# A change to a kernel

A Trainium2 kernel in raw Bass for eight cores. Each change is traced through the code before it is run; then its result is given, and at the end why.

## The kernel

This version passes the check below. Parts that the changes do not touch are left out, as marked.

~~~python
from contextlib import ExitStack
import concourse.bass as bass
import numpy as np
from concourse import mybir
F32 = mybir.dt.float32
F32R = mybir.dt.float32r
I32 = mybir.dt.int32
U8 = mybir.dt.uint8
ACT = mybir.ActivationFunctionType
ALU = mybir.AluOpType
AX = mybir.AxisListType
P = 128
NCORES = 8
NB, NT, NCTX = 16 // NCORES, 256, 64
TOK, CTX = NB * NT, NB * NCTX
TILES = TOK // P
H0, C0 = 16, 8
H1, C1 = 8, 64
INNER = H1 * C1
KEYS = NT + NCTX
# ... lines 21 to 25 left out
LN_EPS = 1e-5
# ... lines 27 to 34 left out
class Layer:
# ... lines 36 to 43 left out
        self.units = -(-self.hidden // P)
# ... lines 45 to 63 left out
    def at(self, u):
# ... lines 65 to 73 left out
L0 = Layer("f0", E0, F0, E0, K0, 2)
L1 = Layer("f1", E1 + 1, F1, E1, K1, 3)
SEL_AT = {L0.name: 0, L1.name: len(L0.patterns) * P}
SEL_COLS = (len(L0.patterns) + len(L1.patterns)) * P
SEL_ROWS = P
WA_COLS = 3 * INNER
def pieces(cols, step):
    return [(at, min(step, cols - at)) for at in range(0, cols, step)]
def by_units(L, n):
# ... lines 83 to 89 stand in the diff
    cos = np.repeat(np.cos(t), 2, axis=1)
    sin = np.repeat(np.sin(t), 2, axis=1)
    sin[:, ::2] *= -1.0
    cos, sin = (np.tile(a, (1, H0)).T.astype(np.float32) for a in (cos, sin))
    scale = np.float32(C0 ** -0.5)
    rope = np.concatenate([cos[:, :NCTX], sin[:, :NCTX], cos[:, QPOS:] * scale, sin[:, QPOS:] * scale], 1)
    eye = np.eye(P, dtype=np.float32)
# ... lines 97 to 102 left out
    for L in (L0, L1):
# ... lines 104 to 116 left out
    both = lambda v: np.tile(v, P // C1)
# ... lines 118 to 133 left out
    n1 = lambda n: cat9(a[f"L1_ffn_Ws{n}"], a[f"L1_ffn_W{n}"]).transpose(0, 2, 1)
# ... lines 135 to 153 left out
def build(nc, ins, out):
    ctx = ExitStack()
    ds = bass.ds
    with ctx:
        def sb(name, shape, dt=F32, scope=ctx):
            return scope.enter_context(nc.sbuf_tensor(name, shape, dt))
        def sem(name):
            return ctx.enter_context(nc.semaphore(name))
        x = sb("x_res", [P, TILES, P])
        eye = sb("eye", [P, P])
# ... lines 164 to 170 left out
        stat, mv = sb("stat", [P, TILES, 6]), sb("mv", [P, TILES, 2])
        rs, nmr = sb("rs", [P, 3, TILES]), sb("nmr", [P, TILES])
        xn = sb("xn", [P, TILES, P])
        ctx_hi, ctx_lo = (sb(n, [P, CTX], F32R) for n in ("ctx_hi", "ctx_lo"))
# ... lines 175 to 181 left out
        wa_raw, wa_lo, wa_hi = split_weights("wa", WA_COLS, ctx)
        w1_raw, w1_lo, w1_hi = split_weights("w1", L1.cols, ctx)
        scope_b = ExitStack()
        xs_hi, xs_lo = (sb(n, [P, TOK], F32R, scope=scope_b) for n in ("xs_hi", "xs_lo"))
# ... lines 186 to 197 stand in the diff
        ctxr = sb("ctxr", [P, P], scope=scope_a)
        ctx_stat, ctx_mv = sb("ctx_stat", [P, 6], scope=scope_a), sb("ctx_mv", [P, 2], scope=scope_a)
# ... lines 200 to 214 left out
        om_rows = sb("om_rows", [P, NB, P], scope=scope_a)
        oT = sb("oT", [P, NB, P], scope=scope_a)
# ... lines 217 to 223 stand in the diff
        sq = sb("sq", [P, 2, INNER], scope=scope_c)
        ss = sb("ss", [P, 2 * TILES + 1, H1], scope=scope_c)
        rqb = sb("rqb", [P, 3, (2 * TILES + 1) * H1], scope=scope_c)
        qcT = sb("qcT", [P, NB, 4, NT], scope=scope_c)
        kcT = sb("kcT", [P, NB, 4, KEYS], scope=scope_c)
        sc = sb("sc", [P, 3, 4, KEYS], scope=scope_c)
# ... lines 230 to 235 stand in the diff
        lno = sb("lno", [P, 2, P], scope=scope_c)
        scope_c.close()
        bank = [ctx.enter_context(nc.psum_tensor(f"bank{i}", [P, 512], F32)) for i in range(8)]
# ... lines 239 to 241 left out
        def col(name):
            k = FIRST["cols"][0] + COLS.index(name)
            return first[:, k:k + 1]
# ... lines 245 to 251 left out
        ctx_loaded, ctxT_loaded, eye_loaded, xq_loaded, xr_loaded, wqk_loaded, wvo_loaded, first_loaded, later_loaded, \
            line_loaded, late_loaded, sel_loaded, stored = (sem(n) for n in (
                "ctx_loaded", "ctxT_loaded", "eye_loaded", "xq_loaded", "xr_loaded", "wqk_loaded", "wvo_loaded",
                "first_loaded", "later_loaded", "line_loaded", "late_loaded", "sel_loaded", "stored"))
        w0_loaded = [sem(f"w0_loaded_{i}") for i in range(len(W0_PIECES))]
        wa_loaded = [sem(f"wa_loaded_{i}") for i in range(len(WA_PIECES))]
        w1_loaded = [sem(f"w1_loaded_{i}") for i in range(len(W1_PIECES))]
        w0_hi_made, wa_hi_made, w1_hi_made = sem("w0_hi_made"), sem("wa_hi_made"), sem("w1_hi_made")
        w0_lo_made, wa_lo_made, w1_lo_made = (sem(n) for n in ("w0_lo_made", "wa_lo_made", "w1_lo_made"))
        rw_ready, gate_ready, own = sem("rw_ready"), sem("gate_ready"), sem("dve_own")
        a_k, a_mctx, a_mean, a_om, a_xq, a_t, a_xqT, a_qp, a_vp, a_barred, a_q, a_vbd, a_s, a_sm, a_exp, \
            a_pt, a_pT0, a_pT1, a_sum, a_pv, a_ou, a_oT, a_y, a_nmr, a_rows, pool_own, a_zero, a_ctxdup, a_eye_r, a_bv, a_line, \
            a_bias = (sem(n) for n in (
# ... lines 265 to 267 left out
                "a_row_means", "a_early_rows", "pool_own", "a_zero", "a_ctxdup", "a_eye_r", "a_value_bias", "a_line",
                "a_bias"))
# ... lines 270 to 278 stand in the diff
            "c_pT1", "c_pT2", "c_pv", "c_oT", "c_y", "c_y_read", "c_x"))
        class FfnSems:
# ... lines 281 to 306 stand in the diff
            if w[0] == "o":
# ... lines 308 to 319 stand in the diff
        block = ctx.enter_context(nc.Block())
        @block.sync
        def _(sp):
# ... lines 323 to 331 left out
            for n, (at, width) in enumerate(W0_PIECES):
                sp.dma_start(w0_raw[:, at:at + width], ins["w0"][:, at:at + width]).then_inc(w0_loaded[n], 16)
            sp.dma_start(wo1[:, :, :], ins["wo1"]).then_inc(late_loaded, 16)
            for n, (at, width) in enumerate(WA_PIECES):
                sp.dma_start(wa_raw[:, at:at + width], ins["wa"][:, at:at + width]).then_inc(wa_loaded[n], 16)
# ... lines 337 to 344 left out
        def _(pool):
# ... lines 346 to 348 left out
            def w1_lo_part(u):
                pool.wait_ge(w1_hi_made, u + 1)
                lo_part(w1_raw, w1_hi, w1_lo, L1.at(u), L1.unit_cols(u)).then_inc(w1_lo_made, 1)
# ... lines 352 to 382 left out
            for r0, c0, n in ((0, 0, E0), (2 * E0, E0, E1)):
                ins_ = pool.tensor_tensor(rw_r[:, r0 + n:r0 + 2 * n], rw[:, c0:c0 + n],
# ... lines 385 to 394 left out
            pool.wait_ge(S_OF[L0.name].rows, 1)
            for u in range(W0_EARLY, W0_EARLY + W0_NEXT):
                w0_lo_part(u)
            pool.wait_ge(S_OF[L0.name].gates, 1)
            for u in range(W0_EARLY + W0_NEXT, L0.units):
                w0_lo_part(u)
            for n in range(len(WA_PIECES)):
                wa_lo_part(n)
            for u in range(L0.units):
# ... lines 404 to 414 stand in the diff
                for u in rest[m * len(rest) // SLOTS:(m + 1) * len(rest) // SLOTS]:
                    w1_lo_part(u)
            for u in range(L1.units):
                h_low(L1, u)
        @block.tensor
        def _(pe):
            def keep_clock_up(n, spare=wo1[:, :, :], to=0, parts=4):
                for _ in range(n):
                    pe.matmul(bank[to][:, 0:parts * P], eye[:, :], spare[:, 0:parts, :].rearrange("p a b -> p (a b)"),
                              start=True, stop=True)
            def pass_a():
# ... lines 426 to 479 left out
                for k, done in ((0, a_pT0), (1, a_pT1)):
                    pe.wait_ge(done, 1)
# ... lines 482 to 492 left out
                pe.wait_ge(a_ou, 1)
                pe.wait_ge(a_oT, 1)
# ... lines 495 to 506 stand in the diff
                    pe.wait_ge(S.x_lo, 1)
                    r0 = 0 if L is L0 else 2 * E0
                    for t in range(TILES):
                        o, part = t * 2 * L.E, slice(t * P, (t + 1) * P)
# ... lines 511 to 515 left out
                def up(u):
                    w = L.width[u]
                    if u >= len(A_BANKS):
                        pe.wait_ge(S.silu, u - len(A_BANKS) + 1)
                    if u >= len(B_BANKS):
                        pe.wait_ge(S.h, u - len(B_BANKS) + 1)
# ... lines 522 to 551 left out
                for u in range(L.units):
# ... lines 553 to 561 left out
                    for p in L.spreads_at(u):
# ... lines 563 to 568 left out
                        at = SEL_AT[L.name] + p * P
                        pe.matmul(bank[G_BANKS[p % 2]][:, :], sel[:, at:at + P], gT[:, :], start=True,
# ... lines 571 to 594 stand in the diff
                    pe.wait_ge(c_o, 4 * b + 4)
                    for t in range(2):
                        for g in range(4):
                            mm = pe.matmul(to[:, t * P:(t + 1) * P], ocT[:, b, g, t * P:(t + 1) * P], wo1[:, g, :],
                                           start=(g == 0), stop=(g == 3))
                    mm.then_inc(c_y, 1)
                    return
                if w[0] == "tc":
                    pe.wait_ge(c_kcn, 1)
                    for k in range(4):
# ... lines 605 to 613 stand in the diff
                            mm = pe.transpose(to[:, k * NT + t * P:k * NT + (t + 1) * P],
                                              from_[:, 2 * b + t, (c + k) * P:(c + k + 1) * P], eye[:, :])
                mm.then_inc(c_turned, 1)
            def c_scores(m, t):
                b, g = divmod(m, 4)
                pe.wait_ge(c_tq, TQ.index(("tq", b, g // 2 * 2)) + 1)
                pe.wait_ge(c_tk, TK.index(("tk", b, g // 2 * 2)) + 1)
                if m + t > 0:
                    pe.wait_ge(c_sm, 4 * m + 2 * t)
                for half in range(2):
                    part = slice(64 * half, 64 * half + 64)
                    pe.matmul(bank[half][:, 0:KEYS], qcT[part, b, g, t * P:(t + 1) * P], kcT[part, b, g, :],
                              start=True, stop=True).then_inc(c_s, 1)
            def c_turn_p(m, kt):
                b = m // 4
                if kt == 0:
# ... lines 630 to 635 stand in the diff
                    t, half = divmod(it, 2)
                    to = half * NT + t * P
                    mm = pe.transpose(bank[PT_BANKS[kt]][0:r, to:to + P], sc[:, m % 3, it, at:at + r], eye[:, :])
                mm.then_inc(c_pt, 1)
            def c_values(m):
# ... lines 641 to 646 stand in the diff
                for kt in range(3):
                    k0, k1 = (0, P) if kt < 2 else (NCTX * b, NCTX * (b + 1))
                    for half in range(2):
                        c0 = (2 * g + half) * C1
                        v = v32[:, 2 * b + kt, c0:c0 + C1] if kt < 2 else vc32[k0:k1, c0:c0 + C1]
                        mm = pe.matmul(bank[4][64 * half:64 * half + 64, 0:NT], v,
# ... lines 653 to 672 stand in the diff
                        c_work(w)
                    if m + AHEAD < SLOTS:
                        c_scores(m + AHEAD, 0)
# ... lines 676 to 682 left out
                for w in END:
                    c_work(w)
            pass_a()
            keep_clock_up(4, wA[:, 0:4, :])
# ... lines 687 to 694 stand in the diff
        @block.scalar
        def _(act):
            def hi_part(raw, hi, at, width):
                return act.copy(hi[:, at:at + width], raw[:, at:at + width])
            def w0_hi_part(u):
                act.wait_ge(w0_loaded[u // W0_UNITS], 16)
                hi_part(w0_raw, w0_hi, L0.at(u), L0.unit_cols(u)).then_inc(w0_hi_made, 1)
            def w1_hi_part(u):
                act.wait_ge(w1_loaded[u // W1_UNITS], 16)
                hi_part(w1_raw, w1_hi, L1.at(u), L1.unit_cols(u)).then_inc(w1_hi_made, 1)
            def pass_a():
# ... lines 706 to 708 left out
                act.dma_start(eye[:, :], ins["eye"]).then_inc(eye_loaded, 16)
# ... lines 710 to 712 left out
                for d in range(2):
                    ins_ = act.copy(ctxdup[:, :, d, :], ctxT[:, :].rearrange("p (b j) -> p b j", b=NB))
# ... lines 715 to 726 left out
                act.activation(ctx32[:, :], bank[6][:, 256:256 + CTX], ACT.Identity, scale=col("ln_x_w"),
                               bias=col("ln_x_b")).then_inc(c_c32, 1)
                act.wait_ge(a_mean, 2)
                act.copy(om_rows[:, :, :], omT[:, :].unsqueeze(2).to_broadcast([P, NB, P])).then_inc(a_om, 1)
                act.wait_ge(c_c32, 1)
                act.copy(ctx_hi[:, :], ctx32[:, :]).then_inc(c_chi, 1)
                for g in range(4):
                    part = slice(4 * g, 4 * g + 4)
                    act.wait_ge(a_sm, g + 1)
                    act.activation(pr[:, part, :], sm[:, part, :], ACT.Exp).then_inc(a_exp, 1)
# ... lines 737 to 739 left out
                act.copy(pT[:, 0:4, :].rearrange("p a b -> p (a b)"), bank[5][:, :]).then_inc(a_pT0, 1)
                act.copy(oT[:, :, 0:P - NCTX], omT[:, :].unsqueeze(2).to_broadcast([P, NB, P - NCTX])).then_inc(a_ou, 1)
                for u in range(hi_early + 3, L0.units):
                    w0_hi_part(u)
                act.wait_ge(a_nmr, 1)
                for t in (0, 2):
# ... lines 746 to 757 stand in the diff
                    w = L.width[u]
                    act.wait_ge(S.up, u + 1)
                    if u >= 2:
                        act.wait_ge(S.h, u - 1)
                    act.activation(act_t[0:w, u % 2, :], bank[A_BANKS[u % 2]][0:w, :], ACT.Silu).then_inc(S.silu, 1)
                def h_high(u):
# ... lines 764 to 767 left out
                    if u >= HS_BUFS:
                        act.wait_ge(S.down, u - HS_BUFS + 1)
                    act.copy(h_hi[0:w, u % HS_BUFS, :], h32[0:w, u % H_BUFS, :]).then_inc(S.hi, 1)
                act.wait_ge(S.turned, 1)
                act.copy(xs_hi[:, :], bank[X_BANK][:, :]).then_inc(S.x_hi, 1)
                if L is L0:
                    for n, piece in enumerate(WA_PIECES):
                        act.wait_ge(wa_loaded[n], 16)
                        hi_part(wa_raw, wa_hi, *piece).then_inc(wa_hi_made, 1)
                act.wait_ge(S.shifted, 1)
                act.activation(gex[:, :, 0:E], lgd[:, :, 0:E], ACT.Exp).then_inc(S.gate_exp, 1)
                for u in range(L.units):
                    silu(u)
                    if u == GATES_IN:
                        act.wait_ge(S.gates_turned, 1)
                        act.copy(gT[:, :], bank[X_BANK][:, :]).then_inc(S.gT, 1)
# ... lines 784 to 786 left out
                    if L is L0:
                        for v in (2 * u - 2, 2 * u - 1):
                            if 0 <= v < L1.units:
                                w1_hi_part(v)
                for v in range(L.units):
# ... lines 792 to 805 stand in the diff
                    _, kind, t = w
                    act.wait_ge(c_proj, PROJECTED.index(w) + 1)
# ... lines 808 to 818 stand in the diff
                _, b, c = w
                act.wait_ge(c_turned, TURNS.index(w) + 1)
                if w[0] == "tq":
                    act.copy(qcT[:, b, c:c + 2, :].rearrange("p a b -> p (a b)"), from_[:, :]).then_inc(c_tq, 1)
                elif w[0] == "tc":
                    for k in range(NB):
                        ins_ = act.activation(kcT[:, k, :, NT:KEYS],
                                              from_[:, :].rearrange("p (c j) -> p c j", c=4)[:, :, k * NCTX:(k + 1) * NCTX],
                                              ACT.Copy, scale=qks[:, 0:1])
                    ins_.then_inc(c_tk, 1)
                else:
                    act.activation(kcT[:, b, c:c + 2, 0:NT], from_[:, :].rearrange("p (c j) -> p c j", c=2), ACT.Copy,
                                   scale=qks[:, 0:1]).then_inc(c_tk, 1)
            def c_exps(m, t):
# ... lines 833 to 835 left out
                for it in (2 * t, 2 * t + 1):
                    s_ = sc[:, m % 3, it, :]
                    at = (1 + 4 * b + t) * H1 + 2 * g + it % 2
                    ins_ = act.activation(s_, s_, ACT.Exp, scale=rqb[:, 1, at:at + 1], bias=small[:, 1, it:it + 1],
                                          accum_out=small[:, 2, it:it + 1])
                ins_.then_inc(c_exp, 1)
            def c_p_in(m):
# ... lines 843 to 846 left out
                act.copy(pcT[:, m % 2, 0, :], bank[PT_BANKS[0]][:, :]).then_inc(c_p0, 1)
                if m >= MIDDLE_BY_ACT:
                    act.wait_ge(c_pt, 3 * m + 2)
                    act.copy(pcT[:, m % 2, 1, :], bank[PT_BANKS[1]][:, :]).then_inc(c_p1, 1)
                act.wait_ge(c_pt, 3 * m + 3)
                part = slice(NCTX * b, NCTX * (b + 1))
                act.copy(pcT[part, m % 2, 2, :], bank[PT_BANKS[2]][part, :]).then_inc(c_p2, 1)
            def c_o_in(m):
                b, g = divmod(m, 4)
                act.wait_ge(c_pv, m + 1)
# ... lines 857 to 866 stand in the diff
                    c_work(RAMP[t])
                    c_exps(1, t)
# ... lines 869 to 885 left out
        def _(dve):
            done = [0]
            def link(ins_):
# ... lines 889 to 900 stand in the diff
                link(dve.tensor_tensor(s, s, a, ALU.mult))
                link(dve.scalar_tensor_tensor(out=s, in0=s, scalar=-10.0 / 3.0, in1=s, op0=ALU.add, op1=ALU.mult))
                link(dve.scalar_tensor_tensor(out=y, in0=s, scalar=5.0, in1=y, op0=ALU.add, op1=ALU.mult))
                link(dve.scalar_tensor_tensor(out=s, in0=y, scalar=-0.5 * f ** 3, in1=y, op0=ALU.mult, op1=ALU.mult))
                link(dve.tensor_tensor(s, s, a, ALU.mult))
                link(dve.scalar_tensor_tensor(out=y, in0=s, scalar=1.5 * f, in1=y, op0=ALU.add, op1=ALU.mult))
                return y
            def tile(t):
                return x[:, t, :]
            def row_stats(tiles):
                for t in tiles:
                    ins_ = dve.bn_stats(stat[:, t, :], tile(t))
                link(ins_)
                for t in tiles:
                    ins_ = dve.bn_aggr(mv[:, t, :], stat[:, t, :])
                link(ins_)
            def rows_in(tiles, mul=1.0, add=LN_EPS):
                some = range(TILES)[tiles]
                r = rsqrt(mv[:, tiles, 1], len(some), mul, add)
                for i, t in enumerate(some):
                    ins_ = dve.tensor_scalar(xn[:, t, :], tile(t), mv[:, t, 0:1], r[:, i:i + 1], ALU.subtract, ALU.mult)
                return ins_
# ... lines 923 to 1003 left out
            def ffn(L):
# ... lines 1005 to 1037 left out
                def hidden(u):
# ... lines 1039 to 1044 left out
                    if L.pattern[u] is None:
                        ins_ = dve.scalar_tensor_tensor(out=h, in0=a, scalar=tg[0:w, L.g:L.g + 1], in1=b,
                                                        op0=ALU.mult, op1=ALU.mult)
                    else:
                        ins_ = dve.tensor_tensor(h, a, b, ALU.mult)
                    ins_.then_inc(S.h, 1)
                def gate(u):
# ... lines 1052 to 1055 left out
                    dve.wait_ge(S.spread, p + 1)
                    dve.wait_ge(S.h, u + 1)
# ... lines 1058 to 1063 stand in the diff
                route()
                for u in range(L.units):
                    hidden(u)
# ... lines 1067 to 1077 stand in the diff
                    dve.tensor_scalar(key_row[:, b, NT:KEYS], kmask[:, b, :], 1.0, -NEG / 2, ALU.subtract, ALU.mult)
# ... lines 1079 to 1085 stand in the diff
            def c_work(w):
                if w[0] == "p" and w[1] != "v":
# ... lines 1088 to 1105 stand in the diff
                small = smalls[m % 3]
                if m >= 3:
                    dve.wait_ge(c_pt, 3 * (m - 2))
                for half in range(2):
                    it = 2 * t + half
                    dve.wait_ge(c_s, 4 * m + it + 1)
                    dve.tensor_tensor_reduce(sc[:, m % 3, it, :], bank[half][:, 0:KEYS], key_row[:, b, :], 1.0, NEG,
                                             ALU.add, ALU.max, small[:, 0, it:it + 1]).then_inc(c_sm, 1)
                dve.wait_ge(c_sm, 4 * m + 2 * t + 2)
                r = rqb[:, 1, :].rearrange("p (j h) -> p j h", h=H1)[:, 1 + 4 * b + t, 2 * g:2 * g + 2]
                dve.scalar_tensor_tensor(out=small[:, 1, 2 * t:2 * t + 2], in0=small[:, 0, 2 * t:2 * t + 2],
                                         scalar=-1.0, in1=r, op0=ALU.mult, op1=ALU.mult).then_inc(c_nb, 1)
            def c_reciprocals(m, t):
                small = smalls[m % 3]
                part = slice(2 * t, 2 * t + 2)
                dve.wait_ge(c_exp, 2 * m + t + 1)
                dve.reciprocal(small[:, 3, part], small[:, 2, part]).then_inc(c_rd, 1)
# ... lines 1123 to 1127 left out
            def c_y_stats(b):
                y = bank_of(("o", b, 0))
                xs = x[:, 2 * b:2 * b + 2, :]
                dve.tensor_tensor(xs, xs, wide(lno[:, 1, :], 2), ALU.add)
                dve.wait_ge(c_y, b + 1)
                for t in range(2):
                    ins_ = dve.bn_stats(c_stat[:, t, :], y[:, t * P:(t + 1) * P])
                link(ins_)
                for t in range(2):
                    ins_ = dve.bn_aggr(c_mv[:, t, :], c_stat[:, t, :])
                link(ins_)
                for t in range(2):
                    ins_ = dve.scalar_tensor_tensor(out=yn[:, t, :], in0=y[:, t * P:(t + 1) * P],
                                                    scalar=c_mv[:, t, 0:1], in1=lno[:, 0, :],
                                                    op0=ALU.subtract, op1=ALU.mult)
                ins_.then_inc(c_yd, 1)
            def c_add(b):
                r = rsqrt(c_mv[:, :, 1], 2)
                dve.wait_ge(c_yd, b + 1)
                for t in range(2):
                    ins_ = dve.scalar_tensor_tensor(out=tile(2 * b + t), in0=yn[:, t, :], scalar=r[:, t:t + 1],
                                                    in1=tile(2 * b + t), op0=ALU.mult, op1=ALU.add)
# ... lines 1150 to 1173 stand in the diff
                c_reciprocals(1, 0)
                c_reciprocals(1, 1)
# ... lines 1176 to 1198 left out
                c_add(1)
            pass_a()
# ... lines 1201 to 1206 stand in the diff
    from concourse.bass_utils import run_bass_kernel_spmd as run
    host = {k: np.asarray(v) for k, v in inputs.items()}
# ... lines 1209 to 1217 left out
~~~

## The check

Each version is built for the chip and then run in the instruction-level simulator with its race detector on. The run must end, and the outputs must be finite and agree with the reference within bounds. A version can fail by a data race, a semaphore race, a deadlock, NaN or inf, wrong values, a read of memory that it has not written, or a refusal by the build. The simulator fills memory that was never written with NaN and refuses most reads of bytes that still belong to an earlier tile.

## Change 1, to the kernel above

~~~diff
--- before.py
+++ after.py
@@ -83,7 +83,7 @@
     return [(L.at(u), sum(L.unit_cols(v) for v in range(u, min(u + n, L.units)))) for u in range(0, L.units, n)]
 W0_UNITS, W1_UNITS = 2, 3
 W0_PIECES, WA_PIECES, W1_PIECES = by_units(L0, W0_UNITS), pieces(WA_COLS, WA_COLS // 2), by_units(L1, W1_UNITS)
-W0_EARLY, W0_NEXT, W1_IN_L0 = 10, 2, 5
+W0_EARLY, W0_NEXT, W1_IN_L0, W1_IN_START = 10, 2, 5, 4
 def constants():
     inv = (1.0 / np.float32(10000.0) ** (np.arange(0, C0, 2, dtype=np.float32) / C0)).astype(np.float32)
     t = np.arange(NT, dtype=np.float32)[:, None] * inv[None, :]
@@ -186,12 +186,12 @@
         act_t = sb("act_t", [P, 2, TOK], scope=scope_b)
         h32 = sb("h32", [P, H_BUFS, TOK], scope=scope_b)
         h_hi, h_lo = (sb(n, [P, HS_BUFS, TOK], F32R, scope=scope_b) for n in ("h_hi", "h_lo"))
-        acc = sb("acc", [P, TOK], scope=scope_b)
         lg, lgd, gex = (sb(n, [P, TILES, E1], scope=scope_b) for n in ("lg", "lgd", "gex"))
         ghot = sb("ghot", [P, TILES, L1.gates], scope=scope_b)
         gred = sb("gred", [P, 3, TILES], scope=scope_b)
         cmp_gt, cmp_eq = (sb(n, [P, TILES, E1 * E1], scope=scope_b) for n in ("cmp_gt", "cmp_eq"))
         gT = sb("gT", [P, TOK], F32R, scope=scope_b)
+        acc = sb("acc", [P, TOK], scope=scope_b)
         w0_raw, w0_lo, w0_hi = split_weights("w0", L0.cols, scope_b)
         scope_b.close()
         scope_a = ExitStack()
@@ -217,7 +217,6 @@
         scope_a.close()
         scope_c = ExitStack()
         kc32, vc32 = (sb(n, [P, INNER], scope=scope_c) for n in ("kc32", "vc32"))
-        key_row = sb("key_row", [P, NB, KEYS], scope=scope_c)
         lat32 = sb("lat32", [P, TOK], scope=scope_c)
         kv_hi, kv_lo = (sb(n, [P, TOK], F32R, scope=scope_c) for n in ("kv_hi", "kv_lo"))
         q32, k32, v32 = (sb(n, [P, TILES, INNER], scope=scope_c) for n in ("q32", "k32", "v32"))
@@ -230,6 +229,7 @@
         smalls = [sb(f"small{i}", [P, 4, 4], scope=scope_c) for i in range(3)]
         pcT = sb("pcT", [P, 2, 3, 512], scope=scope_c)
         ocT = sb("ocT", [P, NB, 4, NT], scope=scope_c)
+        key_row = sb("key_row", [P, NB, KEYS], scope=scope_c)
         yn = sb("yn", [P, 2, P], scope=scope_c)
         c_stat, c_mv = sb("c_stat", [P, 2, 6], scope=scope_c), sb("c_mv", [P, 2, 2], scope=scope_c)
         qks = sb("qks", [P, 1], scope=scope_c)
@@ -270,9 +270,9 @@
         c_csq, c_cn, c_ct, c_c32, c_chi, c_clo, c_kvc, c_kc, c_vc = (sem(n) for n in (
             "c_ctx_squares", "c_ctx_rows", "c_ctx_turned", "c_ctx32", "c_ctx_hi", "c_ctx_lo", "c_ctx_products", "c_ctx_keys",
             "c_ctx_values"))
-        c_setup, c_xn, c_t, c_lat32, c_hi, c_lo, c_proj, c_qk, c_sq, c_ss, c_v, c_rq, c_kcn, c_kn, c_turned, c_tq, c_tk = (
+        c_xn, c_t, c_hi, c_lo, c_proj, c_qk, c_sq, c_ss, c_v, c_rq, c_kcn, c_kn, c_turned, c_tq, c_tk = (
             sem(n) for n in (
-                "c_setup", "c_rows", "c_rows_turned", "c_lat32", "c_kv_hi", "c_kv_lo", "c_projected", "c_qk_read",
+                "c_rows", "c_rows_turned", "c_kv_hi", "c_kv_lo", "c_projected", "c_qk_read",
                 "c_squares", "c_sums", "c_values_read", "c_norms", "c_ctx_keys_normed", "c_keys_normed", "c_qk_turned", "c_qT", "c_kT"))
         c_s, c_sm, c_nb, c_exp, c_rd, c_pn, c_pt, c_p0, c_p1, c_p2, c_pv, c_o, c_y, c_yd, c_x = (sem(n) for n in (
             "c_scores", "c_masked", "c_bias", "c_exp", "c_sum_reciprocals", "c_p_normed", "c_p_turned", "c_pT0",
@@ -281,26 +281,33 @@
             def __init__(self, L):
                 self.rows, self.turned, self.x_hi, self.x_lo, self.logits, self.shifted, self.gate_exp, self.gates, \
                     self.gates_turned, self.gT, self.up, self.silu, self.h, self.gated, self.hi, self.lo, self.down, \
-                    self.spread, self.y_read, self.y_turned, self.x = (sem(f"{L.name}_{n}") for n in (
+                    self.spread, self.y_read, self.y_read_1, self.y_turned, self.x = (sem(f"{L.name}_{n}") for n in (
                         "rows", "turned", "x_hi", "x_lo", "logits", "shifted", "gate_exp", "gates", "gates_turned",
                         "gT", "up", "silu", "h", "gated", "hi", "lo", "down", "spread", "y_read",
-                        "y_turned", "x"))
+                        "y_read_1", "y_turned", "x"))
         S_OF = {L0.name: FfnSems(L0), L1.name: FfnSems(L1)}
         A_BANKS, B_BANKS, Y_BANK, X_BANK = (0, 1), (2, 3, 6), 4, 7
         G_BANKS = (5, X_BANK)
-        START = [("p", "q", 0), ("p", "q", 1), ("p", "k", 0), ("p", "k", 1), ("tq", 0, 0), ("tq", 0, 2),
-                 ("p", "v", 0), ("p", "v", 1), ("p", "k", 2), ("p", "k", 3), ("tc", 0, 0), ("tk", 0, 0), ("tk", 0, 2)]
-        RAMP = [("p", "q", 2), ("p", "q", 3)]
-        BESIDE_SLOT = {0: ([], [("tq", 1, 0), ("tq", 1, 2)]),
-                       1: ([("p", "v", 2), ("p", "v", 3)], [("tk", 1, 0), ("tk", 1, 2)]),
+        Y_TURNED = (X_BANK, 5)
+        C_BANKS = (A_BANKS[L0.units % 2], B_BANKS[(L0.units - 3) % 3])
+        START = [("p", "k", 0), ("p", "k", 1), ("p", "q", 0), ("p", "q", 1), ("tc", 0, 0), ("p", "v", 0), ("p", "v", 1),
+                 ("tq", 0, 0), ("tq", 0, 2), ("tk", 0, 0), ("tk", 0, 2)]
+        START_BANK = dict(zip(START, (5, 2, 6, 4, 1, 0, 3, 6, 4, 7, 5)))
+        RAMP = [("p", "k", 2), ("p", "k", 3)]
+        BESIDE_SLOT = {0: ([], [("p", "q", 2), ("p", "q", 3)]),
+                       1: ([], [("tq", 1, 0), ("tq", 1, 2)]),
+                       2: ([("tk", 1, 0)], [("tk", 1, 2)]),
+                       3: ([("p", "v", 2), ("p", "v", 3)], []),
                        4: ([], [("o", 0, 0)])}
         END = [("o", 1, 0)]
-        WORK = START + RAMP + [w for both in BESIDE_SLOT.values() for part in both for w in part] + END
+        REST = RAMP + [w for both in BESIDE_SLOT.values() for part in both for w in part] + END
+        WORK = START + REST
         QK_TILES = [w for w in WORK if w[0] == "p" and w[1] != "v"]
         V_TILES = [w for w in WORK if w[0] == "p" and w[1] == "v"]
         TQ, TK = [w for w in WORK if w[0] == "tq"], [w for w in WORK if w[0] in ("tc", "tk")]
         TURNS = [w for w in WORK if w[0] in ("tq", "tc", "tk")]
         PROJECTED = [w for w in WORK if w[0] == "p"]
+        KEPT = [w for w in QK_TILES if w[1] == "q" or w in REST]
         def read_of(w):
             if w[0] == "p":
                 return (c_v, V_TILES.index(w) + 1) if w[1] == "v" else (c_sq, QK_TILES.index(w) + 1)
@@ -308,12 +315,13 @@
                 return c_yd, w[1] + 1
             return (c_tq, TQ.index(w) + 1) if w[0] == "tq" else (c_tk, TK.index(w) + 1)
         def bank_of(w):
-            return bank[5 + WORK.index(w) % 2]
+            return bank[START_BANK[w] if w in START else 6 - REST.index(w) % 2]
         def sum_at(kind, t):
             return 1 + 4 * (t // 2) + 2 * (kind == "k") + t % 2
         SLOTS = NB * 4
         AHEAD = 2
         PT_BANKS = (2, 3, 7)
+        N_BANKS = (7, 4)
         MIDDLE_BY_ACT = SLOTS - 2
         def beside(m):
             return BESIDE_SLOT.get(m, ([], []))
@@ -404,11 +412,17 @@
                 h_low(L0, u)
                 if u >= L0.units - W1_IN_L0:
                     w1_lo_part(u - L0.units + W1_IN_L0)
-            rest = list(range(W1_IN_L0, L1.units))
+            rest = list(range(W1_IN_L0 + W1_IN_START, L1.units))
             pool.wait_ge(c_rq, 1)
+            pool.wait_ge(c_kc, 1)
+            pool.wait_ge(c_lo, 1)
             keys = kc32[:, :].rearrange("p (h c) -> p h c", h=H1)
             pool.tensor_tensor(keys, keys, rqb[:, 1, 0:H1].unsqueeze(2).to_broadcast([P, H1, C1]), ALU.mult)\
                 .then_inc(c_kcn, 1)
+            for u in range(W1_IN_L0, W1_IN_L0 + W1_IN_START):
+                if u == W1_IN_L0 + 2:
+                    pool.wait_ge(c_rq, 2)
+                w1_lo_part(u)
             for m in range(SLOTS):
                 for t in range(2):
                     p_normed(m, t)
@@ -495,12 +509,12 @@
                 for b in range(NB):
                     mm = pe.matmul(bank[2][:, b * P:(b + 1) * P], oT[:, b, :], wA[:, 5, :], start=True, stop=True)
                 mm.then_inc(a_y, 1)
-            def c_context():
-                pe.wait_ge(wa_lo_made, len(WA_PIECES))
-                for to, w0 in ((bank[1], INNER), (bank[2], 2 * INNER)):
-                    for q, (xt, wt) in enumerate(((ctx_hi, wa_hi), (ctx_hi, wa_lo), (ctx_lo, wa_hi))):
-                        mm = pe.matmul(to[:, :], xt[:, :], wt[:, w0:w0 + INNER], start=(q == 0), stop=(q == 2))
-                    mm.then_inc(c_kvc, 1)
+            def c_context(n):
+                to, w0 = ((bank[C_BANKS[0]], INNER), (bank[C_BANKS[1]], 2 * INNER))[n]
+                pe.wait_ge(*((S_OF[L0.name].silu, L0.units - 1), (S_OF[L0.name].h, L0.units - 2))[n])
+                for q, (xt, wt) in enumerate(((ctx_hi, wa_hi), (ctx_hi, wa_lo), (ctx_lo, wa_hi))):
+                    mm = pe.matmul(to[:, :], xt[:, :], wt[:, w0:w0 + INNER], start=(q == 0), stop=(q == 2))
+                mm.then_inc(c_kvc, 1)
             def ffn(L, w_hi, w_lo, split_done):
                 S, G = S_OF[L.name], L.gates
                 def logits():
@@ -571,24 +585,36 @@
                                   stop=True).then_inc(S.spread, 1)
                 for v in range(L.units):
                     if L.down_slot(v) >= L.units:
+                        if L is L0 and v >= L.units - 2:
+                            c_context(v - L.units + 2)
                         down(v)
-                pe.wait_ge(S.y_read, 1)
-                for t in range(TILES):
-                    mm = pe.transpose(bank[X_BANK][:, t * P:(t + 1) * P], acc[:, t * P:(t + 1) * P], eye[:, :])
-                mm.then_inc(S.y_turned, 1)
+                for b, read in enumerate((S.y_read, S.y_read_1)):
+                    pe.wait_ge(read, 1)
+                    for t in range(2):
+                        a = b * NT + t * P
+                        mm = pe.transpose(bank[Y_TURNED[b]][:, t * P:(t + 1) * P], acc[:, a:a + P], eye[:, :])
+                    mm.then_inc(S.y_turned, 1)
             def c_work(w):
-                n, to = WORK.index(w), bank_of(w)
-                if n >= 2:
-                    pe.wait_ge(*read_of(WORK[n - 2]))
+                to = bank_of(w)
+                if w in REST:
+                    n = REST.index(w)
+                    pe.wait_ge(*(read_of(REST[n - 2]) if n >= 2 else ((c_tq, 1), (c_tk, 3))[n]))
+                else:
+                    free = {("p", "k", 0): (S_OF[L0.name].x, NB), ("p", "v", 0): (c_kc, 1), ("p", "v", 1): (c_vc, 1)}
+                    if w in free:
+                        pe.wait_ge(*free[w])
                 if w[0] == "p":
                     _, kind, t = w
                     w0 = {"q": 0, "k": INNER, "v": 2 * INNER}[kind]
                     hi, lo = kv_hi[:, t * P:(t + 1) * P], kv_lo[:, t * P:(t + 1) * P]
+                    if w in RAMP:
+                        pe.wait_ge(c_lo, 2)
                     for q, (xt, wt) in enumerate(((hi, wa_hi), (hi, wa_lo), (lo, wa_hi))):
-                        if n == 0 and q == 2:
-                            pe.wait_ge(c_lo, 1)
+                        if q == 2 and w in START[:2]:
+                            continue
                         mm = pe.matmul(to[:, :], xt, wt[:, w0:w0 + INNER], start=(q == 0), stop=(q == 2))
-                    mm.then_inc(c_proj, 1)
+                    if w not in START[:2]:
+                        mm.then_inc(c_proj, 1)
                     return
                 _, b, c = w
                 if w[0] == "o":
@@ -605,9 +631,9 @@
                         mm = pe.transpose(to[:, k * P:(k + 1) * P], kc32[:, k * P:(k + 1) * P], eye[:, :])
                 else:
                     if w[0] == "tq":
-                        pe.wait_ge(c_qk, QK_TILES.index(("p", "q", 2 * b + 1)) + 1)
+                        pe.wait_ge(c_qk, KEPT.index(("p", "q", 2 * b + 1)) + 1)
                     else:
-                        pe.wait_ge(c_kn, b + 1)
+                        pe.wait_ge(c_kn, 3 if b else 1 + c // 2)
                     from_ = q32 if w[0] == "tq" else k32
                     for k in (0, 1):
                         for t in range(2):
@@ -630,6 +656,8 @@
                     pe.wait_ge(c_pn, 2 * m + 2)
                 if m > 0:
                     pe.wait_ge((c_p0, c_p1, c_p2)[kt], m)
+                elif kt == 1:
+                    pe.wait_ge(c_v, 2)
                 at = kt * P if kt < 2 or b == 0 else KEYS - P
                 r = P if kt < 2 or b == 1 else NCTX
                 for it in range(4):
@@ -641,6 +669,8 @@
                 b, g = divmod(m, 4)
                 for what in (c_p0, c_p1, c_p2):
                     pe.wait_ge(what, m + 1)
+                if m == 0:
+                    pe.wait_ge(c_lo, 2)
                 pe.wait_ge(c_v, V_TILES.index(("p", "v", 2 * b + 1)) + 1)
                 if m > 0:
                     pe.wait_ge(c_o, m)
@@ -653,20 +683,32 @@
                                        pcT[k0:k1, m % 2, kt, half * NT:(half + 1) * NT],
                                        start=(kt == 0), stop=(kt == 2))
                 mm.then_inc(c_pv, 1)
+            def turn_rows(b):
+                pe.wait_ge(c_xn, b + 1)
+                if b == 1:
+                    pe.wait_ge(c_tq, 2)
+                for t in range(2):
+                    mm = pe.transpose(bank[N_BANKS[b]][:, t * P:(t + 1) * P], xn[:, 2 * b + t, :], eye[:, :])
+                mm.then_inc(c_t, 1)
             def pass_c():
-                pe.wait_ge(c_xn, 1)
-                for t in range(TILES):
-                    mm = pe.transpose(bank[7][:, t * P:(t + 1) * P], xn[:, t, :], eye[:, :])
-                mm.then_inc(c_t, 1)
-                keep_clock_up(1)
+                turn_rows(0)
+                keep_clock_up(1, parts=2, to=3)
                 pe.wait_ge(c_hi, 1)
-                for w in START:
+                for w in START[:2]:
+                    c_work(w)
+                pe.wait_ge(c_lo, 1)
+                for _, _, t in START[:2]:
+                    pe.matmul(bank_of(("p", "k", t))[:, :], kv_lo[:, t * P:(t + 1) * P], wa_hi[:, INNER:2 * INNER],
+                              start=False, stop=True).then_inc(c_proj, 1)
+                for w in START[2:]:
                     c_work(w)
                 c_scores(0, 0)
+                turn_rows(1)
                 c_scores(0, 1)
-                for t in range(2):
-                    c_work(RAMP[t])
-                    c_scores(1, t)
+                c_scores(1, 0)
+                c_work(RAMP[0])
+                c_scores(1, 1)
+                c_work(RAMP[1])
                 for m in range(SLOTS):
                     first, second = beside(m)
                     for w in first:
@@ -687,8 +729,7 @@
             pe.wait_ge(rw_ready, 1)
             pe.wait_ge(c_clo, 1)
             ffn(L0, w0_hi, w0_lo, lambda u: pe.wait_ge(w0_lo_made, u + 1))
-            c_context()
-            keep_clock_up(3)
+            keep_clock_up(2, to=1)
             pass_c()
             keep_clock_up(8)
             ffn(L1, w1_hi, w1_lo, lambda u: pe.wait_ge(w1_lo_made, u + 1))
@@ -746,12 +787,6 @@
                     ins_ = act.activation(xn[:, t, :], x[:, t, :], ACT.Identity, scale=rs[:, 1, t:t + 1],
                                           bias=nmr[:, t:t + 1])
                 ins_.then_inc(a_rows, 1)
-            def c_context_in():
-                act.wait_ge(c_kvc, 1)
-                act.copy(kc32[:, :], bank[1][:, :])
-                act.activation(sq[:, 1, :], bank[1][:, :], ACT.Square).then_inc(c_csq, 1)
-                act.wait_ge(c_kvc, 2)
-                act.copy(vc32[:, :], bank[2][:, :]).then_inc(c_vc, 1)
             def ffn(L):
                 S, E, G = S_OF[L.name], L.E, L.gates
                 def silu(u):
@@ -792,14 +827,25 @@
                     if L.high_slot(v) >= L.units:
                         h_high(v)
                 if L is L0:
+                    act.wait_ge(c_kvc, 1)
+                    act.activation(sq[:, 1, :], bank[C_BANKS[0]][:, :], ACT.Square).then_inc(c_csq, 1)
                     act.activation(warm[:, :], tg[:, 0:1], ACT.Exp)
                 act.wait_ge(S.down, L.units)
-                act.copy(acc[:, :], bank[Y_BANK][:, :]).then_inc(S.y_read, 1)
-            def c_inputs():
-                act.wait_ge(c_t, 1)
-                for to, done in ((kv_hi, c_hi), (lat32, c_lat32)):
-                    act.activation(to[:, :], bank[7][:, :], ACT.Identity, scale=col("ln_l_w"),
-                                   bias=col("ln_l_b")).then_inc(done, 1)
+                act.copy(acc[:, 0:NT], bank[Y_BANK][:, 0:NT]).then_inc(S.y_read, 1)
+            def c_context_in():
+                act.copy(kc32[:, :], bank[C_BANKS[0]][:, :]).then_inc(c_kc, 1)
+                act.wait_ge(c_kvc, 2)
+                act.copy(vc32[:, :], bank[C_BANKS[1]][:, :]).then_inc(c_vc, 1)
+            def c_inputs(b):
+                act.wait_ge(c_t, b + 1)
+                act.activation(kv_hi[:, b * NT:(b + 1) * NT], bank[N_BANKS[b]][:, 0:NT], ACT.Identity,
+                               scale=col("ln_l_w"), bias=col("ln_l_b")).then_inc(c_hi, 1)
+            def c_square(w):
+                n = QK_TILES.index(w)
+                act.wait_ge(c_proj, PROJECTED.index(w) + 1)
+                if n >= 1:
+                    act.wait_ge(c_ss, n)
+                act.activation(sq[:, n % 2, :], bank_of(w)[:, :], ACT.Square).then_inc(c_sq, 1)
             def c_work(w):
                 from_ = bank_of(w)
                 if w[0] == "p":
@@ -808,11 +854,9 @@
                     if kind == "v":
                         act.copy(v32[:, t, :], from_[:, :]).then_inc(c_v, 1)
                         return
-                    n = QK_TILES.index(w)
                     act.copy((q32 if kind == "q" else k32)[:, t, :], from_[:, :]).then_inc(c_qk, 1)
-                    if n >= 1:
-                        act.wait_ge(c_ss, n)
-                    act.activation(sq[:, n % 2, :], from_[:, :], ACT.Square).then_inc(c_sq, 1)
+                    if w in REST:
+                        c_square(w)
                     return
                 if w[0] == "o":
                     return
@@ -857,10 +901,13 @@
                 act.copy(ocT[:, b, g, :], bank[4][:, 0:NT]).then_inc(c_o, 1)
             def pass_c():
                 c_context_in()
-                c_inputs()
-                act.wait_ge(c_setup, 1)
-                for w in START:
+                c_inputs(0)
+                for w in START[:4]:
+                    c_square(w)
+                for w in (("p", "q", 0), ("p", "q", 1), ("tc", 0, 0), ("tq", 0, 0), ("tq", 0, 2), ("p", "v", 0),
+                          ("tk", 0, 0), ("tk", 0, 2), ("p", "v", 1)):
                     c_work(w)
+                c_inputs(1)
                 c_exps(0, 0)
                 c_exps(0, 1)
                 for t in range(2):
@@ -889,12 +936,12 @@
                 done[0] += 1
                 ins_.then_inc(own, 1)
                 dve.wait_ge(own, done[0])
-            def rsqrt(v, n, mul=1.0, add=LN_EPS, least=None, buf=rs, at=0):
-                a, y, s = (buf[:, k, at:at + n] for k in range(3))
+            def rsqrt(v, n, mul=1.0, add=LN_EPS, least=None, buf=rs, at=0, extra=0):
                 if least is None:
-                    link(dve.tensor_scalar(a, v, mul, add, ALU.mult, ALU.add))
+                    link(dve.tensor_scalar(buf[:, 0, at:at + n], v, mul, add, ALU.mult, ALU.add))
                 else:
-                    link(dve.tensor_scalar(a, v, least, None, ALU.max))
+                    link(dve.tensor_scalar(buf[:, 0, at:at + n], v, least, None, ALU.max))
+                a, y, s = (buf[:, k, at:at + n + extra] for k in range(3))
                 link(dve.tensor_scalar(y.bitcast(I32), a.bitcast(I32), -0.5, float(MAGIC), ALU.mult, ALU.add))
                 f = 3.0 / 8.0
                 link(dve.tensor_tensor(s, y, y, ALU.mult))
@@ -1058,6 +1105,8 @@
                     dve.tensor_tensor(h, h, bank[G_BANKS[p % 2]][0:w, :], ALU.mult).then_inc(S.gated, 1)
                 if L is L1:
                     rows_in(slice(2, TILES)).then_inc(S.rows, 1)
+                if L is L0:
+                    c_setup_all()
                 dve.wait_ge(S.x_hi, 1)
                 dve.tensor_tensor(xs_lo[:, :], bank[X_BANK][:, :], xs_hi[:, :].bitcast(F32), ALU.subtract)\
                    .then_inc(S.x_lo, 1)
@@ -1067,11 +1116,20 @@
                     for v in range(L.units):
                         if max(v, GATES_IN + 1) == u:
                             gate(v)
-                dve.wait_ge(S.y_turned, 1)
-                for b in range(NB):
-                    xs = x[:, 2 * b:2 * b + 2, :]
-                    y = bank[X_BANK][:, b * NT:(b + 1) * NT].rearrange("p (t d) -> p t d", t=2)
-                    dve.tensor_tensor(xs, y, xs, ALU.add).then_inc(S.x, 1)
+                if L is L0:
+                    dve.wait_ge(c_csq, 1)
+                    c_sum(0, sq[:, 1, :])
+                    dve.wait_ge(c_ss, 1)
+                    rsqrt(ss[:, 0, :], H1, least=1e-24, buf=rqb, at=0)
+                    dve.engine_nop().then_inc(c_rq, 1)
+                dve.wait_ge(S.down, L.units)
+                dve.tensor_copy(acc[:, NT:2 * NT], bank[Y_BANK][:, NT:2 * NT]).then_inc(S.y_read_1, 1)
+            def residual(L, b):
+                S = S_OF[L.name]
+                dve.wait_ge(S.y_turned, b + 1)
+                xs = x[:, 2 * b:2 * b + 2, :]
+                y = bank[Y_TURNED[b]][:, 0:NT].rearrange("p (t d) -> p t d", t=2)
+                dve.tensor_tensor(xs, y, xs, ALU.add).then_inc(S.x, 1)
             def c_setup_all():
                 for b in range(NB):
                     dve.memset(key_row[:, b, 0:NT], 0.0)
@@ -1079,7 +1137,14 @@
                 for k, name in enumerate(("ln_o_w", "ln_o_b")):
                     dve.tensor_scalar(lno[:, k, :], row(name), tg[:, 1:2], None, ALU.mult)
                 link(dve.tensor_scalar(qks[:, :], col("q_scale"), col("k_scale"), float(C1 ** 0.5), ALU.mult, ALU.mult))
-                dve.engine_nop().then_inc(c_setup, 1)
+            def c_low(b):
+                part = slice(b * NT, (b + 1) * NT)
+                dve.wait_ge(c_t, b + 1)
+                link(dve.tensor_scalar(lat32[:, part], bank[N_BANKS[b]][:, 0:NT], col("ln_l_w"), col("ln_l_b"), ALU.mult,
+                                       ALU.add))
+                dve.wait_ge(c_hi, b + 1)
+                dve.tensor_tensor(kv_lo[:, part], lat32[:, part], kv_hi[:, part].bitcast(F32), ALU.subtract)\
+                   .then_inc(c_lo, 1)
             def c_sum(n, source):
                 dve.tensor_reduce(ss[:, n, :], source.rearrange("p (h c) -> p h c", h=H1), AX.X, ALU.add)\
                    .then_inc(c_ss, 1)
@@ -1088,18 +1153,33 @@
                     n = QK_TILES.index(w)
                     dve.wait_ge(c_sq, n + 1)
                     c_sum(sum_at(w[1], w[2]), sq[:, n % 2, :])
-            def scaled(keys, n):
-                inv = rqb[:, 1, n * H1:(n + 1) * H1].unsqueeze(2).to_broadcast([P, H1, C1])
-                k3 = keys.rearrange("p (h c) -> p h c", h=H1)
-                return dve.tensor_tensor(k3, k3, inv, ALU.mult)
+            def scaled(to, keys, n, h0=0, h1=H1):
+                inv = rqb[:, 1, n * H1 + h0:n * H1 + h1].unsqueeze(2).to_broadcast([P, h1 - h0, C1])
+                part = slice(h0 * C1, h1 * C1)
+                of_heads = lambda a: a[:, part].rearrange("p (h c) -> p h c", c=C1)
+                return dve.tensor_tensor(of_heads(to), of_heads(keys), inv, ALU.mult)
             def c_norms(b):
-                n0, n1 = (0, 5) if b == 0 else (5, 9)
-                dve.wait_ge(c_ss, 5 if b == 0 else 9)
-                rsqrt(ss[:, n0:n1, :].rearrange("p j h -> p (j h)"), (n1 - n0) * H1, least=1e-24, buf=rqb, at=n0 * H1)
+                n0, n1 = (1, 5) if b == 0 else (5, 9)
+                dve.wait_ge(c_ss, n1)
+                if b == 0:
+                    e0 = n1 * H1
+                    dve.tensor_scalar(rqb[:, 0, e0:e0 + 2], mv[:, 2:4, 1], 1.0 + LN_EPS, LN_EPS * LN_EPS, ALU.mult, ALU.add)
+                rsqrt(ss[:, n0:n1, :].rearrange("p j h -> p (j h)"), (n1 - n0) * H1, least=1e-24, buf=rqb, at=n0 * H1,
+                      extra=2 if b == 0 else 0)
                 dve.engine_nop().then_inc(c_rq, 1)
-                dve.wait_ge(c_qk, QK_TILES.index(("p", "k", 2 * b + 1)) + 1)
+                if b == 0:
+                    for h0 in (0, H1 // 2):
+                        for t in range(2):
+                            ins_ = scaled(k32[:, t, :], bank_of(("p", "k", t))[:, :], sum_at("k", t), h0, h0 + H1 // 2)
+                        ins_.then_inc(c_kn, 1)
+                    for t in (2, 3):
+                        ins_ = dve.tensor_scalar(xn[:, t, :], tile(t), mv[:, t, 0:1], rqb[:, 1, e0 + t - 2:e0 + t - 1],
+                                                 ALU.subtract, ALU.mult)
+                    ins_.then_inc(c_xn, 1)
+                    return
+                dve.wait_ge(c_qk, KEPT.index(("p", "k", 2 * b + 1)) + 1)
                 for t in (2 * b, 2 * b + 1):
-                    ins_ = scaled(k32[:, t, :], sum_at("k", t))
+                    ins_ = scaled(k32[:, t, :], k32[:, t, :], sum_at("k", t))
                 ins_.then_inc(c_kn, 1)
             def c_masked(m, t):
                 b, g = divmod(m, 4)
@@ -1150,24 +1230,23 @@
                 link(ins_)
                 row_stats((2 * b, 2 * b + 1))
             def pass_c():
-                dve.wait_ge(S_OF[L0.name].x, NB)
-                row_stats(range(TILES))
-                rows_in(slice(0, TILES), 1.0 + LN_EPS, LN_EPS * LN_EPS).then_inc(c_xn, 1)
-                dve.wait_ge(c_csq, 1)
-                c_sum(0, sq[:, 1, :])
-                c_setup_all()
-                dve.wait_ge(c_lat32, 1)
-                dve.tensor_tensor(kv_lo[:, :], lat32[:, :], kv_hi[:, :].bitcast(F32), ALU.subtract).then_inc(c_lo, 1)
+                residual(L0, 0)
+                dve.wait_ge(S_OF[L0.name].x, 1)
+                row_stats((0, 1))
+                rows_in(slice(0, 2), 1.0 + LN_EPS, LN_EPS * LN_EPS).then_inc(c_xn, 1)
+                residual(L0, 1)
+                c_low(0)
+                dve.wait_ge(S_OF[L0.name].x, 2)
+                row_stats((2, 3))
                 for w in START[:4]:
                     c_work(w)
                 c_norms(0)
-                for w in START[4:]:
-                    c_work(w)
                 c_masked(0, 0)
                 c_masked(0, 1)
+                c_reciprocals(0, 0)
+                c_low(1)
+                c_reciprocals(0, 1)
                 c_masked(1, 0)
-                c_reciprocals(0, 0)
-                c_reciprocals(0, 1)
                 c_masked(1, 1)
                 for w in RAMP:
                     c_work(w)
@@ -1201,6 +1280,8 @@
             ffn(L0)
             pass_c()
             ffn(L1)
+            for b in range(NB):
+                residual(L1, b)
 PER_CORE = ("x", "ctx_1024", "mask_BxS2_bf0", "mask_BxS2_bk0")
 def kernel(**inputs):
     import concourse.bacc as bacc
~~~

### Trace

1. Diff in order.
- `W1_IN_START = 4` is added.
- `acc` moves behind `gT` in scope_b. `key_row` moves behind `ocT` in scope_c.
- `c_setup` and `c_lat32` go, and `y_read_1` is added per layer.
- `Y_TURNED = (7, 5)`, `C_BANKS`, `START_BANK`, `REST`, `KEPT` and `N_BANKS = (7, 4)` are new. START, RAMP and BESIDE_SLOT are reordered.
- Pool: extra waits `c_kc`, `c_lo`, and four `w1_lo_part` before the slots.
- PE: `c_context(n)` moves in front of the last two `down`s. `acc` is turned in two halves. `c_work` has new waits. `turn_rows(b)` and clock fillers into banks 1 and 3 are added.
- ACT: the context square moves into the FFN, `acc` is copied by halves, `c_inputs(b)` and `c_square` are new.
- DVE: `c_setup_all` and the context norm move into `ffn(L0)`. `residual`, `c_low(b)`, `extra` in `rsqrt`, and keys scaled straight from PSUM are new.

2. C_BANKS. `A_BANKS[L0.units % 2]` was last used by unit units-2, whose silu makes `silu` equal units-1; that is the wait. `B_BANKS[(L0.units - 3) % 3]` was last used by unit units-3, whose `h` makes the count units-2; that is the other wait. Both closed. The unit count itself is left out. `START_BANK` zips to k0:5, k1:2, q0:6, q1:4, tc:1, v0:0, v1:3, tq00:6, tq02:4, tk00:7, tk02:5. The `free` table makes v0 (bank 0) wait for `c_kc` and v1 (bank 3) for `c_vc`. Those waits match readers of `bank[C_BANKS[0]]` and `bank[C_BANKS[1]]`, so the layout is written for C_BANKS = (0, 3), i.e. an even unit count that is 1 mod 3 (16 or 22, above the 12 early units).

3. START projections. k0 into bank 5 waits `S.x` 2, after the second residual has read it. k1 into bank 2 and q0 into bank 6 follow the FFN's last hidden reads, which `down` needed. q1 into bank 4 follows `y_read` and `y_read_1`. k0 and k1 hold back their third product; it comes with `start=False` in the same banks after `c_lo` 1. `c_proj` therefore counts k0, k1, q0, q1, v0, v1, the order of PROJECTED. Closed.

4. Turns. tq00 in bank 6 waits `c_qk` 2; KEPT begins q0, q1, so index 1 gives 2, and ACT squared both before copying. tk00 in bank 7 waits `c_kn` 1, after `c_low(0)` read bank 7. tk02 in bank 5 waits `c_kn` 2, when both head halves have been read from banks 5 and 2. For b=1 the third increment is awaited. Closed.

5. Could the square buffer be overwritten early? `c_ss` is 1 after the context sum. n=1 writes `sq[:, 1, :]` after `c_ss` 1, n=2 writes `sq[:, 0, :]` after `c_ss` 2, n=3 after 3. `c_norms(0)` waits `c_ss` 5 = context plus four. Good.

6. Could a cycle arise? PE runs scores(0,0), turn_rows(1), scores(0,1). turn_rows(1) needs `c_xn` 2 (end of `c_norms(0)`) and `c_tq` 2; neither needs a later PE item. ACT's `c_inputs(1)` needs `c_t` 2, then the exps. DVE runs masked(0,0), masked(0,1), reciprocals(0,0), `c_low(1)`, reciprocals(0,1), masked(1,0). scores(1,0) needs `c_sm` 4, RAMP[0] needs `c_lo` 2, scores(1,1) needs `c_sm` 6. All come earlier. No cycle in the printed lines.

7. REST banks: n=0 is bank 6 after `c_tq` 1 (tq00 read), n=1 is bank 5 after `c_tk` 3 (tc, tk00, tk02). The first `c_turn_p` into bank 3 waits `c_v` 2, v1's read. Scores into banks 0 and 1 follow `c_tk` 2, and ACT read v0 before tk00. Fine.

8. `rsqrt` with `extra=2`: at=8, n=32, so columns 8 to 41 of 72. Columns 40 and 41 of plane 0 are written by the preceding `tensor_scalar` from `mv`, before the linked instruction. The `xn` reads come before `c_norms(1)` reuses those columns. Closed.

9. The early scope_c writes (`sq`, `ss`, `rqb`, `key_row`, `lno`, `qks`) during `ffn(L0)` may share bytes with scope_b or scope_a. H_BUFS, HS_BUFS and the weight widths are left out, so the overlap cannot be computed. The moves of `acc` and `key_row` address it, and nothing printed shows a clash.

10. Clock fillers. `keep_clock_up(2, to=1)` writes bank 1, last read by the final silu, which precedes the last `down`. Closed. `keep_clock_up(1, parts=2, to=3)` executes `pe.matmul(bank[to][:, 0:parts * P], ...)`, that is bank 3, columns 0 to 255. By step 2 bank 3 holds the context values until ACT executes `act.copy(vc32[:, :], bank[C_BANKS[1]][:, :]).then_inc(c_vc, 1)`. Which wait stands between that read and this write?

11. PE's waits between its last `down` and this write are `y_read` 1, `y_read_1` 1 and, in `turn_rows(0)`, `c_xn` 1. ACT raises `y_read` with the acc copy, then runs the kc32 copy, then the vc32 copy, so `y_read` says nothing of the vc32 copy. `y_read_1` comes from DVE after `S.down`. `c_xn` 1 comes from DVE after `residual(L0, 0)`, `row_stats((0, 1))` and `rows_in`; those wait on `y_turned` 1, `x` 1 and `own` only. DVE's earlier ACT wait is `c_csq`, also before the copy. The waits that would cover it, `c_hi` 1 (ACT's next instruction) and `c_vc` 1 at v1, both come after the filler. So nothing orders the ACT read of bank 3 and the TensorE write to it.

12. Its weight. The write is also a `start=True` one over the values themselves, so an early filler would destroy columns 0 to 255 of the context values. The Trainium skill's PSUM page says TensorE writing and ScalarE reading one bank and quadrant at once is a collision. In likely timing, the DVE chain of statistics and the rsqrt steps is longer than two ACT copies, so values would probably survive; the race detector asks for an order, not for likely timing.

13. Forecast. The other new waits close, and the hidden overlap of scope_c stays open. The first fault expected is the unordered filler write to bank 3 against ACT's vc32 copy, which holds on every schedule, given that C_BANKS[1] is 3 as the `c_vc` wait of v1 indicates. A data race is the forecast.

Verdict before the run: it fails with a data race (chance of passing: 20 in 100).

### Result

The version failed with a data race.

~~~text
PsumBankConflict: PSUM bank conflict (core 0): DVE READ(bank4) and the earlier Activation READ(bank4) both use PSUM bank 4, partitions 0-31, and nothing orders them: the earlier instruction is Activation instruction #101 and engine DVE is only synchronized with Activation instructions through #99.
Prior Instruction I-1779 : ACT TensorCopy wait:S[f0_down]>=16 out=[dt.float32@acc_set:[[512, 128], [1, 256]]] in=[dt.float32@bank4_set:[[512, 128], [1, 256]]]  update:S[f0_y_read]++1
Current Instruction I-2401 : DVE TensorCopy wait:S[f0_down]>=16 out=[dt.float32@acc_set+256:[[512, 128], [1, 256]]] in=[dt.float32@bank4_set+256:[[512, 128], [1, 256]]]  update:S[f0_y_read_1]++1
~~~

## Trying a fix

The message names two reads of bank 4. ACT instruction I-1779 copies columns 0 to 255 into `acc`, and DVE instruction I-2401 copies columns 256 to 511. Both wait only for `f0_down` 16, so neither is ordered after the other; DVE is synchronized with ACT through #99, and the ACT copy is #101. The change set this off by splitting the copy between the engines. Disjoint columns do not help, because the bank is shared. DVE must wait for `S.y_read` 1, which also implies the finished sums. The same slip stands in `c_low(b)`: its `lat32` read and the `kv_hi` read of `c_inputs(b)` share `N_BANKS[b]` after `c_t` b+1. Its `c_hi` wait has to come first. Step 11's filler into bank 3 is also unordered against the `vc32` copy; bank 1 is free until `tc`.

~~~diff
--- before.py
+++ after.py
@@ -693,5 +693,5 @@
             def pass_c():
                 turn_rows(0)
-                keep_clock_up(1, parts=2, to=3)
+                keep_clock_up(1, parts=2, to=1)
                 pe.wait_ge(c_hi, 1)
                 for w in START[:2]:
@@ -1123,5 +1123,5 @@
                     rsqrt(ss[:, 0, :], H1, least=1e-24, buf=rqb, at=0)
                     dve.engine_nop().then_inc(c_rq, 1)
-                dve.wait_ge(S.down, L.units)
+                dve.wait_ge(S.y_read, 1)
                 dve.tensor_copy(acc[:, NT:2 * NT], bank[Y_BANK][:, NT:2 * NT]).then_inc(S.y_read_1, 1)
             def residual(L, b):
@@ -1140,8 +1140,7 @@
             def c_low(b):
                 part = slice(b * NT, (b + 1) * NT)
-                dve.wait_ge(c_t, b + 1)
+                dve.wait_ge(c_hi, b + 1)
                 link(dve.tensor_scalar(lat32[:, part], bank[N_BANKS[b]][:, 0:NT], col("ln_l_w"), col("ln_l_b"), ALU.mult,
                                        ALU.add))
-                dve.wait_ge(c_hi, b + 1)
                 dve.tensor_tensor(kv_lo[:, part], lat32[:, part], kv_hi[:, part].bitcast(F32), ALU.subtract)\
                    .then_inc(c_lo, 1)
~~~

Each pair of reads now runs ACT first and DVE second, and the filler writes a bank whose last reader was a silu before the final `down`. No cycle appears: ACT raises `y_read` and `c_hi` without needing the DVE copies behind them, and `c_low` already waited for `c_hi`. No semaphore total changes. The main risk is an overlap of early scope_c writes with scope_b, whose sizes are left out. Chance of passing: 66 in 100.

The patched version passed the check.

The run confirms that the patched version passes; it was not run on a chip. The patch cures the fault: every shared-bank read pair it touches now has an order. The try is wrong to find the slip in `c_low(b)` for both b. Only `c_low(0)` lacked the order. Before `c_low(1)`, DVE has passed the `c_exp` 1 wait of `c_reciprocals(0, 0)`, and ACT raises `c_exp` only after its `c_inputs(1)` read. The patch gives up the overlap of the two `acc` copies and of the `kv_hi` and `lat32` reads of bank 7, but keeps the split between ACT and DVE. The hunks for `c_low` and the filler were never tested alone, so neither is proven necessary by a run.

## Why change 1 failed

The rule that decides goes by PSUM bank and partitions, not by address, and two reads on different engines count; the Trainium skill's PSUM page states it. Before the change one ACT copy emptied all of `bank[Y_BANK]`, and ACT also made both reads of the turned rows, so queue order sufficed.

A chip would be harmed if the reads overlap: the page measured ScalarE read against VectorE read on one bank and quadrant, disjoint columns included, ending in a collision error with mostly wrong data.

The trace in hindsight. The outcome was reached by a wrong cause: steps 10 to 13 blame the filler in bank 3, while the message names two reads of bank 4. Step 1 is false in "`acc` is copied by halves", listed under ACT: ACT copies columns 0 to 255, DVE columns 256 to 511. Step 13 is false in "The other new waits close": the bank 4 readers have no wait between them, and in `c_low(0)` DVE reads bank 7 after the same `c_t` 1 as ACT's `c_inputs(0)`, a pair that no message named.

Step 2 rested on an unprinted unit count; the message gives 16, so `C_BANKS` is (0, 3) as inferred. The filler's missing order stands in the failing code, though no message named it; the patched version sends it to bank 1. Step 9 rested on left-out sizes; the patched version passed and moves no tensor, which speaks against a clash there.

To carry over. When a change splits work on a PSUM bank between two engines, such as one evacuation between ACT and DVE, check that something orders the two accesses, directly or through other waits, wherever they touch the same quadrant. Reads count too, and disjoint columns do not keep them apart.
